# A change to a kernel

A Trainium2 kernel in raw Bass. Each change is traced through the code before it is run; then its result is given, and at the end why.

## The inputs

From the reference program:

~~~python
kernel_name = 'mk_audio_tower_d1_tok_audfeat4096_r4_644864'
~~~

The reference program's inputs, by name, type and shape:

~~~text
x: float32 [16, 64, 2048]
L0_tok_conv_in_w: float32 [128, 64, 7]
L0_tok_dw_w: float32 [128, 1, 5]
L0_tok_dw_b: float32 [128]
L0_tok_pw_w: float32 [128, 128, 1]
L0_tok_gn1_w: float32 [128]
L0_tok_gn1_b: float32 [128]
L0_tok_gn2_w: float32 [128]
L0_tok_gn2_b: float32 [128]
L0_attn_w_qa: float32 [1024, 384]
L0_attn_g_qa: float32 [384]
L0_attn_w_qb: float32 [384, 6144]
L0_attn_w_kva: float32 [1024, 192]
L0_attn_g_kva: float32 [128]
L0_attn_w_kvb: float32 [128, 8192]
L0_attn_w_o: float32 [4096, 1024]
L0_ffn_W_base: float32 [1024, 1024]
L0_ffn_b_base: float32 [1024]
L0_ffn_W_router: float32 [8, 1024]
L0_ffn_A: float32 [8, 16, 1024]
L0_ffn_B: float32 [8, 1024, 16]
~~~

## The kernel

This version passes the check below. Parts that the changes do not touch are left out, as marked.

~~~python
from contextlib import ExitStack
import concourse.bass as bass
from concourse import mybir
F32 = mybir.dt.float32
F16 = mybir.dt.float16
I32 = mybir.dt.int32
ALU = mybir.AluOpType
ACT = mybir.ActivationFunctionType
AX = mybir.AxisListType
B, CI, T, CH = 16, 64, 2048, 128
TAPS, PAD, DW_TAPS, DW_PAD = 7, 3, 5, 2
XW = T + 2 * PAD
PAIRS = (TAPS + 1) // 2
D = T // 2
P = 128
KT = D // P
QR, KVR, RD, NH = 384, 128, 64, 32
QT = QR // P
QK = RD + 128
TOK = B * CH
CHUNK = 512
HEADS = 4
GROUPS = NH // HEADS
QUAD = 4
QUADS = B // QUAD
ROUNDS = GROUPS * QUADS
RAW_Q, RAW_K, RAW_V, RAW_O, RAW_R = 0, QR, QR + P, QR + 2 * P, QR + 2 * P + D
# ... lines 28 to 37 left out
QC_S, KC_S = 2.0**6, 2.0**6
KR_S, QRO_S = 2.0**7, 2.0**7
WP_S, WR_S, M_S = 2.0**9, 2.0**8, 2.0**10
QP_S = QC_S * WP_S / 2.0**7
PR_S = 2.0**12
O_S = 2.0**8
# ... lines 44 to 60 left out
def wait_apart(eng, passed, *waits):
    for sem, value in waits:
        eng.wait_ge(sem, value)
    eng.sem_inc(passed, 1)
class Chain:
    def __init__(self, eng, sem, batch, per, passed=None):
        self.eng, self.sem, self.base, self.per, self.n = eng, sem, batch * per, per, 0
        self.passed = passed
    def __call__(self, ins, apart=True):
        self.n += 1
        assert self.n <= self.per
        ins.then_inc(self.sem, 1)
        if self.n < self.per and apart:
            if self.passed:
                wait_apart(self.eng, self.passed, (self.sem, self.base + self.n))
            else:
                self.eng.wait_ge(self.sem, self.base + self.n)
# ... lines 78 to 83 left out
def token_phase(nc, keep, raw_loaded, x_d, wc_d, wqk_d, pw_d, rows_d, params_d, consts_d, heads_d):
    AHEAD, MID, HID, PROJ, TAIL = -2, 1, 2, 3, 4
    LAST = B - 1
    with ExitStack() as ctx:
        def sb(name, shape, dt=F32):
            return ctx.enter_context(nc.sbuf_tensor(name, shape, dt))
        def pb(name):
            return ctx.enter_context(nc.psum_tensor(name, [P, CHUNK], F32))
        def sem(name):
            return ctx.enter_context(nc.semaphore(name))
        x_f = keep["wide0"]
        x_h = [keep["wide1"][:, :].bitcast(F16)[:, i * XW:(i + 1) * XW] for i in range(2)]
        x_l = [sb(f"x_l{i}", [P, XW], F16) for i in range(2)]
# ... lines 97 to 99 left out
        dw_h, dw_l = sb("dw_h", [P, D], F16), sb("dw_l", [P, D], F16)
        hid = sb("hid", [P, D])
        ht_h, ht_l = sb("ht_h", [P, D], F16), sb("ht_l", [P, D], F16)
        q_g, k_g, k_n = sb("q_g", [P, QR]), sb("k_g", [P, KVR]), sb("k_n", [P, KVR])
        diag = sb("diag", [P, P])
        kr_a, kr_b, kr2 = sb("kr_a", [P, RD]), sb("kr_b", [P, RD]), sb("kr2", [P, 2 * RD])
# ... lines 106 to 112 left out
        junk = sb("junk", [P, QR], F16)
        ss, rv, ry, rt, nrm, rinv = (sb(n, [P, 2]) for n in ("ss", "rv", "ry", "rt", "nrm", "rinv"))
        conv_ps = [pb("conv_ps0"), pb("conv_ps1")]
        stat_ps, turn_ps = pb("stat_ps"), pb("turn_ps")
        pw_ps = [pb("pw_ps0"), pb("pw_ps1")]
        q_ps, kv_ps = pb("q_ps"), pb("kv_ps")
        raw = {n: keep["resid"][:, (B - 6) * D + at:(B - 6) * D + at + width] for n, at, width in (
# ... lines 120 to 126 stand in the diff
         st1_ready, st2_ready, stat_done, s_copied, gn_step, gelu1_done, dw_step, dw_hi, dw_lo, pw_done,
         bn2_done, gelu2_done, bn3_step, ln_step, hid_done, ht_done, ht_hi, ht_lo, proj_done, ss_done,
         rms_step, rinv_done, q_taken, diag_done, kn_done, kr_step, tail1_done, tail2_done, t1_hi, t1_lo,
         kc_hi, kc_lo, t2_hi, t2_lo) = (sem(n) for n in (
             "pool_passed dve_passed zeroed zeroed_x x_loaded x_hi x_lo conv_done y1_copied bn1_done "
             "st1_ready st2_ready stat_done s_copied gn_step gelu1_done dw_step dw_hi dw_lo pw_done "
             "bn2_done gelu2_done bn3_step ln_step hid_done ht_done ht_hi ht_lo proj_done ss_done "
# ... lines 134 to 137 left out
        params, gains, resid = keep["params"], keep["gains"], keep["resid"]
        ident = keep["consts"][:, 0:P]
        cos, sin = keep["consts"][:, P:P + RD], keep["consts"][:, P + RD:P + 2 * RD]
# ... lines 141 to 148 left out
        def need(eng, sem, value, most):
            if isinstance(value, int):
# ... lines 151 to 153 left out
            eng.wait_ge(sem, value)
        @block.sync
        def _(sp):
            def load(b):
                sp.dma_start(x_f[0:CI, PAD:PAD + T], x_d[bass.ds(b, 1), :, :].rearrange("a c t -> (a c) t")
                             ).then_inc(x_loaded, 16)
                sp.dma_start(x_f[CI:P, PAD - 1:PAD - 1 + T],
                             x_d[bass.ds(b, 1), :, :].rearrange("a c t -> (a c) t")).then_inc(x_loaded, 16)
            sp.dma_start(raw["wc"], wc_d).then_inc(w_loaded["wc"], 16)
            sp.wait_ge(zeroed_x, 2)
            load(0)
            sp.dma_start(keep["params"][:, :], params_d).then_inc(w_loaded["params"], 16)
            sp.dma_start(raw["pw"], pw_d).then_inc(w_loaded["pw"], 16)
            sp.dma_start(raw["wqk"], wqk_d).then_inc(w_loaded["wqk"], 16)
            sp.dma_start(keep["consts"][:, :], consts_d).then_inc(w_loaded["consts"], 16)
            sp.dma_start(keep["gains"][:, :], rows_d.partition_broadcast(P)).then_inc(w_loaded["gains"], 16)
            with sp.Fori(1, B) as b:
                sp.wait_ge(x_hi, b)
                sp.wait_ge(x_lo, b)
                load(b)
            sp.wait_ge(x_hi, B)
            sp.wait_ge(x_lo, B)
            sp.dma_start(keep["wide0"][:, 0:RAW], heads_d[0, :, :]).then_inc(raw_loaded[0], 16)
            sp.wait_ge(conv_done, 4 * B)
            sp.dma_start(keep["wide1"][:, 0:RAW], heads_d[1, :, :]).then_inc(raw_loaded[1], 16)
        @block.scalar
        def _(act):
            scales = {"wc": CW_S, "pw": PW_S, "wqk": AW_S}
            def weights_high(n, at=slice(None)):
                act.wait_ge(w_loaded[n], 16)
                act.activation(keep[f"{n}_h"][:, at], raw[n][:, at], ACT.Copy, scale=scales[n]
                               ).then_inc(w_hi[n], 1)
            def x_high(b, p):
                act.wait_ge(x_loaded, b * 32 + 32)
                need(act, conv_done, b * 4 - 4, 4 * B)
                act.activation(x_h[p][:, :], x_f[:, :], ACT.Copy).then_inc(x_hi, 1)
            def copy_y1(i, p, c):
# ... lines 191 to 193 left out
                act.activation(y1[p][:, c * CHUNK:(c + 1) * CHUNK], conv_ps[c % 2][:, :], ACT.Copy
                               ).then_inc(y1_copied, 1)
                if isinstance(i, int) and i == 1:
                    weights_high("wqk", QUARTERS[c])
            def hidden_high(b, hf):
                act.wait_ge(ht_done, b * 2 + (hf + 1))
                if hf == 0:
                    need(act, proj_done, b, B)
                act.activation(ht_h[:, hf * CHUNK:(hf + 1) * CHUNK], turn_ps[:, :], ACT.Copy,
                               scale=LN_S).then_inc(ht_hi, 1)
# ... lines 204 to 212 stand in the diff
                    x_high(1, 1)
                if ok(PROJ):
                    hidden_high(i - PROJ, 0)
                if ok(0):
                    copy_y1(i, p, 1)
                if ok(PROJ):
# ... lines 219 to 226 left out
                if ok(HID):
                    b = i - HID
                    act.wait_ge(gn_step, i * GN_STEPS)
                    for hf in range(2):
                        act.activation(resid[:, bass.ds(b * D + hf * CHUNK, CHUNK)], pw_ps[hf][:, :],
                                       ACT.Gelu, bias=c12[:, 3:4], scale=c12[:, 2:3]).then_inc(gelu2_done, 1)
                if ok(TAIL):
                    b = i - TAIL
                    act.wait_ge(kn_done, b + 1)
                    act.activation(keep["kc_h"][:, bass.ds(b * P, P)], k_n[:, :], ACT.Copy, scale=KC_S
# ... lines 237 to 239 left out
                if ok(TAIL):
                    b = i - TAIL
                    act.wait_ge(tail1_done, b + 1)
                    act.activation(keep["qct_h"][:, :, bass.ds(b * P, P)],
                                   turn_ps[:, 0:QR].rearrange("p (k n) -> p k n", k=QT),
                                   ACT.Copy, scale=QC_S).then_inc(t1_hi, 1)
                    act.activation(keep["kct_h"][:, bass.ds(b * P, P)], turn_ps[:, QR:QR + P],
                                   ACT.Copy, scale=KC_S).then_inc(t1_hi, 1)
                if ok(MID):
# ... lines 249 to 251 left out
                    act.activation(dw_h[:, :], dw[:, :], ACT.Copy, scale=DW_S).then_inc(dw_hi, 1)
# ... lines 253 to 279 left out
        def _(pool):
# ... lines 281 to 284 left out
            pool.memset(keep["mean_mat"][:, :], 1.0 / P).then_inc(zeroed, 1)
# ... lines 286 to 288 left out
            def group_norms(i):
                waits = [(s_copied, i)]
                if not isinstance(i, int) or i >= 2:
                    waits.append((gelu1_done, i - MID if not isinstance(i, int) else min(i - MID, B)))
                if not isinstance(i, int) or i >= 3:
                    waits.append((gelu2_done, i * 2 - 2 * HID))
                wait_apart(pool, pool_passed, *waits)
# ... lines 296 to 306 left out
            def latent_scales(b):
                waits = [(ss_done, b * 2 + 2)]
                if not isinstance(b, int) or b >= 1:
                    waits.append((rinv_done, b))
                wait_apart(pool, pool_passed, *waits)
# ... lines 312 to 318 left out
            def layer_norm(b):
                waits = [(bn3_step, b * 3 + 3)]
                if not isinstance(b, int) or b >= 1:
                    waits.append((hid_done, b))
                wait_apart(pool, pool_passed, *waits)
# ... lines 324 to 341 left out
            pool.wait_ge(w_loaded["params"], 16)
            pipeline(pool, body, AHEAD, lags, TAIL)
        @block.vector
        def _(dve):
            dve.memset(x_f[:, 0:PAD], 0.0).then_inc(zeroed_x, 1)
            dve.memset(x_f[:, PAD - 1 + T:], 0.0).then_inc(zeroed_x, 1)
            def low(out, src, scale, high, done):
                dve.scalar_tensor_tensor(out=out, in0=src, scalar=scale, in1=high, op0=ALU.mult,
                                         op1=ALU.subtract).then_inc(done, 1)
# ... lines 351 to 353 left out
            def stats1(i, p, c):
                dve.wait_ge(y1_copied, i * 4 + (c + 1))
                dve.bn_stats(bn1[:, c, :], y1[p][:, c * CHUNK:(c + 1) * CHUNK]).then_inc(bn1_done, 1)
# ... lines 357 to 363 left out
            def tap(b, k):
                if k == 0:
                    dve.wait_ge(gelu1_done, b + 1)
                    need(dve, dw_lo, b, B)
                    dve.tensor_scalar(dw[:, :], g1[:, 0:2 * D:2], params[:, 0:1], params[:, 5:6],
                                      ALU.mult, ALU.add).then_inc(dw_step, 1)
                else:
                    dve.wait_ge(dw_step, b * DW_TAPS + k)
                    dve.scalar_tensor_tensor(out=dw[:, :], in0=g1[:, k:k + 2 * D - 1:2],
                                             scalar=params[:, k:k + 1], in1=dw[:, :],
                                             op0=ALU.mult, op1=ALU.add).then_inc(dw_step, 1)
# ... lines 375 to 378 left out
            def take_latents(b):
# ... lines 380 to 387 left out
                dve.tensor_tensor(kr_a[:, :], kv_ps[:, KVR:KVR + RD], cos, ALU.mult).then_inc(kr_step, 1)
# ... lines 389 to 398 left out
            def latent_norms(b):
# ... lines 400 to 406 left out
                dve.tensor_scalar(diag[:, :], ident, rinv[:, 0:1], None, ALU.mult).then_inc(diag_done, 1)
                dve.tensor_scalar(k_n[:, :], k_g[:, :], rinv[:, 1:2], None, ALU.mult).then_inc(kn_done, 1)
            def body(i, p, ok):
# ... lines 410 to 414 left out
                if isinstance(i, int) and i == 2:
                    for n in ("consts", "gains"):
                        dve.wait_ge(w_loaded[n], 16)
# ... lines 418 to 449 left out
                if ok(HID):
# ... lines 451 to 455 left out
                    waits = [(bn3_step, b * 3 + 2)]
                    if not isinstance(b, int) or b >= 1:
                        waits.append((ln_step, b * LN_STEPS))
                    wait_apart(dve, dve_passed, *waits)
# ... lines 460 to 463 left out
                if ok(0):
                    stats1(i, p, 3)
                    waits = [(bn1_done, i * 4 + 4)]
                    if not isinstance(i, int) or i >= 1:
                        waits.append((stat_done, i))
                    wait_apart(dve, dve_passed, *waits)
# ... lines 470 to 493 left out
            dve.wait_ge(w_loaded["params"], 16)
            pipeline(dve, body, -1, lags, TAIL)
        @block.tensor
        def _(pe):
# ... lines 498 to 543 left out
            def body(i, p, ok):
# ... lines 545 to 547 left out
                if isinstance(i, int) and i == 3:
                    pe.wait_ge(w_lo["wqk"], 4)
                    pe.wait_ge(w_loaded["consts"], 16)
# ... lines 551 to 570 left out
                if ok(TAIL):
# ... lines 572 to 578 left out
                    pe.transpose(turn_ps[:, QR:QR + P], k_n[:, :], ident).then_inc(tail1_done, 1)
                if ok(PROJ):
                    project(i - PROJ, 1)
                if ok(TAIL):
# ... lines 583 to 585 left out
                    pe.transpose(turn_ps[:, 0:P], kr2[:, :], ident).then_inc(tail2_done, 1)
# ... lines 587 to 596 left out
class Round:
    def __init__(self, eng, t, parity=None):
        self.eng, self.t, self.known, self.kept = eng, t, isinstance(t, int), {}
        self.parity = t % 2 if self.known else parity
    def held(self, name, value, most):
        if name not in self.kept:
            self.kept[name] = fresh(self.eng, value, most)
        return self.kept[name]
    @property
    def slot(self):
        return self.held("slot", self.t * QUAD, ROUNDS * QUAD)
    @property
    def group(self):
        return self.held("group", self.t // QUADS, GROUPS)
    @property
    def side(self):
        return self.held("side", (self.t // QUADS) % 2, 1)
    @property
    def tok(self):
        return self.held("tok", (self.t % QUADS) * (QUAD * P), TOK - QUAD * P)
    @property
    def half(self):
        if self.parity is not None:
            return self.parity * (HEADS * CHUNK)
        return self.held("half", (self.t % 2) * (HEADS * CHUNK), HEADS * CHUNK)
    @property
    def place(self):
        return self.held("place", self.t % HEADS, HEADS - 1)
def attention_phase(nc, keep, raw_loaded, heads_d):
    with ExitStack() as ctx:
        def sb(name, shape, dt=F32):
            return ctx.enter_context(nc.sbuf_tensor(name, shape, dt))
        def pb(name, dt=F32):
            return ctx.enter_context(nc.psum_tensor(name, [P, CHUNK], dt))
        def sem(name):
            return ctx.enter_context(nc.semaphore(name))
        raws = [keep["wide0"], keep["wide1"]]
        wp_h, wp_l = sb("wp_h", [P, 2, QT, HEADS, P], F16), sb("wp_l", [P, 2, QT, HEADS, P], F16)
# ... lines 635 to 657 stand in the diff
        EXP_SCALE = QK ** -0.5 / (QP_S * KC_S)
        block = ctx.enter_context(nc.Block())
        def rounds(eng, start, body):
            def run(t, more, parity=None):
                def at(k):
                    if isinstance(t, int) and not 0 <= t + k < ROUNDS:
                        return None
                    return Round(eng, t + k if k else t, parity if k == 0 or parity is None else 1 - parity)
                body(at(-1), at(0), at(1), more)
            start()
            run(0, True)
            with eng.Fori(1, ROUNDS - HEADS - 2, 2) as t:
                run(t, True, 1)
                run(t + 1, True, 0)
            run(ROUNDS - HEADS - 1, True)
            with eng.Fori(ROUNDS - HEADS, ROUNDS - 1) as t:
                run(t, False)
# ... lines 675 to 686 stand in the diff
                act.activation(out, src, ACT.Copy, scale=scale).then_inc(done, 1)
            def prod_high(h, p, sd, k, part, bank, fresh):
                act.wait_ge(prod_done, h * 3 + part + 1)
                if part == 0:
                    high(wp_h[:, bass.ds(sd, 1), :, bass.ds(k, 1), :].rearrange("p a t k n -> p (a t) (k n)"),
                         bank[:, 0:QR].rearrange("p (t n) -> p t n", t=QT), WP_S, prod_hi)
                    if not fresh:
                        act.wait_ge(rope_done, h * 4 - 15)
                    high(wr_h[:, bass.ds(sd, 1), :, bass.ds(k * RD, RD)].rearrange("p a t n -> p (a t) n"),
                         raws[p][:, RAW_R:RAW].rearrange("p (t n) -> p t n", t=QT), WR_S, wr_hi)
                else:
                    if not fresh:
                        act.wait_ge(out_done, h * 8 - 31)
                    high(m_h[:, bass.ds((sd * HEADS + k) * D + (part - 1) * CHUNK, CHUNK)], bank[:, :],
                         M_S, prod_hi)
            def query_high(r, j, bank=qp_ps):
                act.wait_ge(qp_done, r.slot + (j + 1))
                if not r.known or r.t >= 2:
                    act.wait_ge(s_done, r.slot - 4)
                high(qp_h[:, bass.ds(r.half + j * CHUNK, CHUNK)], bank[:, :],
                     QP_S / (QC_S * WP_S), qp_hi)
            def rope_high(s):
# ... lines 709 to 715 stand in the diff
            def start():
                for h in range(HEADS):
                    for part in range(3):
                        prod_high(h, h % 2, 0, h, part, start_banks[(3 * h + part) % 4], True)
# ... lines 720 to 726 stand in the diff
                    act.wait_ge(prod_done, now.t * 3 + 3 * HEADS)
                    act.wait_ge(wr_lo, now.t + HEADS)
                    load(now.t + HEADS + 1, 1 - now.parity)
                for j in range(QUAD):
# ... lines 731 to 755 stand in the diff
            def low(out, src, scale, high, done):
                dve.scalar_tensor_tensor(out=out, in0=src, scalar=scale, in1=high, op0=ALU.mult,
                                         op1=ALU.subtract).then_inc(done, 1)
            def prod_low(h, p, sd, k, part, bank):
                dve.wait_ge(prod_hi, h * 3 + part + 1)
                if part == 0:
                    at = (slice(None), bass.ds(sd, 1), slice(None), bass.ds(k, 1), slice(None))
                    low(wp_l[at].rearrange("p a t k n -> p (a t) (k n)"),
                        bank[:, 0:QR].rearrange("p (t n) -> p t n", t=QT), WP_S,
                        wp_h[at].rearrange("p a t k n -> p (a t) (k n)"), prod_lo)
                    dve.wait_ge(wr_hi, h + 1)
                    at = (slice(None), bass.ds(sd, 1), slice(None), bass.ds(k * RD, RD))
                    low(wr_l[at].rearrange("p a t n -> p (a t) n"),
                        raws[p][:, RAW_R:RAW].rearrange("p (t n) -> p t n", t=QT), WR_S,
                        wr_h[at].rearrange("p a t n -> p (a t) n"), wr_lo)
                else:
                    at = bass.ds((sd * HEADS + k) * D + (part - 1) * CHUNK, CHUNK)
                    low(m_l[:, at], bank[:, :], M_S, m_h[:, at], prod_lo)
            def query_low(r, j, bank=qp_ps):
                dve.wait_ge(qp_hi, r.slot + (j + 1))
                at = bass.ds(r.half + j * CHUNK, CHUNK)
                low(qp_l[:, at], bank[:, :], QP_S / (QC_S * WP_S), qp_h[:, at], qp_lo)
# ... lines 778 to 783 stand in the diff
                dve.tensor_tensor(rb[:, :, 0:HR], x[:, :, HR:RD],
                                  sin[:, None, 0:HR].broadcast_to([P, HEADS, HR]), ALU.mult
                                  ).then_inc(rot_step, 1)
                dve.tensor_tensor(rb[:, :, HR:RD], x[:, :, 0:HR],
# ... lines 788 to 799 stand in the diff
                dve.scalar_tensor_tensor(out=resid[:, at], in0=out_ps[hf][:, :], scalar=1.0 / (O_S * M_S),
                                         in1=resid[:, at], op0=ALU.mult, op1=ALU.add).then_inc(out_added, 1)
            def start():
# ... lines 803 to 809 stand in the diff
                for j in range(QUAD):
                    s = now.slot + j
                    dve.wait_ge(s_done, s + 1)
                    dve.tensor_reduce(mx[:, :], s_ps[:, :].rearrange("p (h n) -> p h n", h=HEADS), AX.X,
                                      ALU.max).then_inc(max_step, 1)
                    dve.wait_ge(max_step, s * 2 + 1)
                    if before or j:
                        dve.wait_ge(exp_done, s * 4)
                    dve.tensor_scalar(nmx[:, :], mx[:, :], -EXP_SCALE, None, ALU.mult).then_inc(max_step, 1)
                    if after or j < QUAD - 1:
                        rotate(s + 1)
                    dve.wait_ge(exp_done, s * 4 + 4)
                    dve.reciprocal(rrec[:, :], rsum[:, :]).then_inc(norm_step, 1)
                    dve.wait_ge(norm_step, s * 2 + 1)
                    dve.tensor_tensor(prob[:, :, :], prob[:, :, :],
                                      rrec[:, :, None].broadcast_to([P, HEADS, P]), ALU.mult
                                      ).then_inc(norm_step, 1)
# ... lines 827 to 845 stand in the diff
                    dve.wait_ge(out_added, ROUNDS * 8)
            rounds(dve, start, body)
        @block.tensor
        def _(pe):
            def products(h, p, part, bank, free):
                raw = raws[p]
                if part == 0:
                    pe.wait_ge(raw_loaded[p], (h - p) * 8 + 16)
                if not isinstance(free, int) or free > 0:
# ... lines 855 to 859 left out
                else:
                    at = RAW_O + (part - 1) * CHUNK
                    last = pe.matmul(bank[:, :], raw[:, RAW_V:RAW_V + P], raw[:, at:at + CHUNK],
                                     start=True, stop=True)
                last.then_inc(prod_done, 1)
            def queries(r, j, bank=qp_ps, free=0):
                pe.wait_ge(prod_lo, r.group * (3 * HEADS) + (3 * j + 1))
                if not r.known or r.t or j > free:
                    pe.wait_ge(qp_lo, r.slot + (j - free))
                side, tok = fresh(pe, r.side, 1), fresh(pe, r.tok, TOK - QUAD * P)
                n = 0
                for w, q in ((wp_h, qct_h), (wp_l, qct_h), (wp_h, qct_l)):
                    for k in range(QT):
                        last = pe.matmul(bank[:, :],
                                         w[:, bass.ds(side, 1), k, j, :].rearrange("p a n -> p (a n)"),
                                         q[:, k, bass.ds(tok, CHUNK)], start=n == 0, stop=n == 3 * QT - 1)
                        n += 1
                last.then_inc(qp_done, 1)
            def rope(r, j):
                if j == 0:
                    pe.wait_ge(wr_lo, r.group * HEADS + HEADS)
                if not r.known or r.t or j:
                    pe.wait_ge(rot_step, r.slot * 4 + (4 * j - 1))
                side, tok = fresh(pe, r.side, 1), fresh(pe, r.tok, TOK - QUAD * P)
# ... lines 884 to 901 left out
            def scores(r, j, operands):
# ... lines 903 to 905 left out
                if not r.known or r.t or j:
                    pe.wait_ge(exp_done, r.slot * 4 + 4 * j)
                out = [s_ps[:, h * P:(h + 1) * P] for h in range(HEADS)]
# ... lines 909 to 912 left out
                pe.wait_ge(zt_turned, r.slot * 16 + (16 * j + 16))
                for h in range(HEADS):
                    pe.matmul(out[h], zt[:, h, :], rope_h, start=False, stop=False)
                    last = pe.matmul(out[h], zt[:, h, :], rope_l, start=False, stop=h == HEADS - 1)
                last.then_inc(s_done, 1)
            def outputs(r, j):
                pe.wait_ge(o_lo, r.slot + (j + 1))
                if j == 0:
                    pe.wait_ge(prod_lo, r.group * (3 * HEADS) + 3 * HEADS)
                side = fresh(pe, r.side, 1)
                for hf in range(2):
                    if not r.known or r.t or j:
                        pe.wait_ge(out_added, r.slot * 2 + (j * 2 + hf - 1))
                    for h in range(HEADS):
                        at = bass.ds(side * (HEADS * D) + (h * D + hf * CHUNK), CHUNK)
                        pe.matmul(out_ps[hf][:, :], ot_h[:, h, :], m_h[:, at], start=h == 0, stop=False)
                        pe.matmul(out_ps[hf][:, :], ot_h[:, h, :], m_l[:, at], start=False, stop=False)
                        last = pe.matmul(out_ps[hf][:, :], ot_l[:, h, :], m_h[:, at], start=False,
                                         stop=h == HEADS - 1)
                    last.then_inc(out_done, 1)
            def start():
# ... lines 934 to 940 stand in the diff
                for j in range(QUAD):
                    s = now.slot + j
                    scores(now, j, operands)
                    if after or j < QUAD - 1:
                        if j < QUAD - 1:
                            rope(now, j + 1)
                        else:
                            rope(after, 0)
                    if before or j:
                        if j:
# ... lines 951 to 973 stand in the diff
def ffn_phase(nc, keep, wb_d, ha_d, lb_d, bias_d, out_d):
    with ExitStack() as ctx:
        def sb(name, shape, dt=F32):
            return ctx.enter_context(nc.sbuf_tensor(name, shape, dt))
        def pb(name):
            return ctx.enter_context(nc.psum_tensor(name, [P, CHUNK], F32))
        def sem(name):
            return ctx.enter_context(nc.semaphore(name))
        stage = sb("stage", [P, KT, D])
        raw_ha, raw_lb = sb("raw_ha", [P, KT * HA]), sb("raw_lb", [P, D])
        wb_h, wb_l = sb("wb_h", [P, KT, D], F16), sb("wb_l", [P, KT, D], F16)
        ha_h, ha_l = sb("ha_h", [P, KT, HA], F16), sb("ha_l", [P, KT, HA], F16)
        lb_h, lb_l = sb("lb_h", [P, D], F16), sb("lb_l", [P, D], F16)
        bias = sb("bias", [P, D])
        hid = sb("hid2", [P, D])
        ht_h = [sb(f"fht_h{i}", [P, D], F16) for i in range(2)]
        ht_l = [sb(f"fht_l{i}", [P, D], F16) for i in range(2)]
# ... lines 991 to 1000 left out
        hwt_h, hwt_l = sb("hwt_h", [P, P], F16), sb("hwt_l", [P, P], F16)
        turn_ps = [pb("fturn0"), pb("fturn1")]
        ha_ps, hwt_ps = pb("ha_ps"), pb("hwt_ps")
        out_ps = [[pb(f"fout{i}{j}") for j in range(2)] for i in range(2)]
        (pool_passed, dve_passed, filled, powered, ln_step, coef, hid_done, biased, ht_done, ht_hi, ht_lo, ha_done, route_step, ex_done, hw_done,
         hwt_done, hwt_hi, hwt_lo, out_done, result_done, split_hi, split_lo, small_hi, small_lo) = (
            sem(n) for n in (
                "fpool_passed fdve_passed filled fpowered fln_step fcoef fhid_done biased fht_done fht_hi fht_lo ha_done route_step ex_done "
                "hw_done hwt_done hwt_hi hwt_lo fout_done result_done split_hi split_lo small_hi small_lo").split())
        stage_loaded = [sem(f"stage_loaded{k}") for k in range(KT)]
        small_loaded = [sem(f"small_loaded{i}") for i in range(3)]
        stored = [sem(f"stored{i}") for i in range(2)]
# ... lines 1013 to 1015 left out
        resid, ident = keep["resid"], keep["consts"][:, 0:P]
# ... lines 1017 to 1019 left out
        def _(sp):
            sp.dma_start(raw_ha[:, :], ha_d).then_inc(small_loaded[0], 16)
            for k in range(KT):
                sp.dma_start(stage[:, k, :], wb_d[:, k, :]).then_inc(stage_loaded[k], 16)
                if k == 3:
                    sp.dma_start(bias[:, :], bias_d.partition_broadcast(P)).then_inc(small_loaded[2], 16)
            sp.dma_start(raw_lb[:, :], lb_d).then_inc(small_loaded[1], 16)
            def store(b, p):
                sp.wait_ge(result_done, b * 2 + 2)
# ... lines 1029 to 1033 left out
            for p in range(2):
                sp.wait_ge(stored[p], B // 2 * 16)
        @block.scalar
        def _(act):
# ... lines 1038 to 1040 left out
            def split_weights(tiles):
                for k in tiles:
                    act.wait_ge(stage_loaded[k], 16)
                    act.activation(wb_h[:, k, :], stage[:, k, :], ACT.Copy, scale=AW_S).then_inc(split_hi, 1)
            def body(i, p, ok):
# ... lines 1046 to 1055 left out
                if ok(0):
# ... lines 1057 to 1059 left out
                    act.activation(hwt_h[:, :], hwt_ps[:, 0:P], ACT.Copy, scale=HW_S * UN).then_inc(hwt_hi, 1)
                if ok(-1):
                    for hf in range(2):
                        act.wait_ge(ht_done, i * 2 + hf + 3)
                        act.activation(ht_h[1 - p][:, hf * CHUNK:(hf + 1) * CHUNK], turn_ps[hf][:, :],
                                       ACT.Copy, scale=LN_S).then_inc(ht_hi, 1)
                if isinstance(i, int) and i == -1:
                    split_weights(range(EARLY, KT))
                    act.wait_ge(small_loaded[1], 16)
                    act.activation(lb_h[:, :], raw_lb[:, :], ACT.Copy, scale=LB_S).then_inc(small_hi, 1)
# ... lines 1070 to 1072 left out
        def _(pool):
            def body(i, p, ok):
                later = not isinstance(i, int)
                if ok(0):
# ... lines 1077 to 1085 left out
                    at = bass.ds(i * D, D)
                    pool.tensor_tensor(resid[:, at], resid[:, at], bias[:, :], ALU.add).then_inc(biased, 1)
# ... lines 1088 to 1091 left out
        def _(dve):
            def low(out, src, scale, high, done):
                dve.scalar_tensor_tensor(out=out, in0=src, scalar=scale, in1=high, op0=ALU.mult,
                                         op1=ALU.subtract).then_inc(done, 1)
# ... lines 1096 to 1101 left out
            def body(i, p, ok):
# ... lines 1103 to 1149 left out
                if ok(0):
# ... lines 1151 to 1153 left out
                    for hf in range(2):
                        dve.wait_ge(out_done, i * 2 + hf + 1)
                        dve.scalar_tensor_tensor(out=result[p][:, hf * CHUNK:(hf + 1) * CHUNK],
                                                 in0=out_ps[p][hf][:, :], scalar=UN,
                                                 in1=resid[:, bass.ds(i * D + hf * CHUNK, CHUNK)],
                                                 op0=ALU.mult, op1=ALU.add).then_inc(result_done, 1)
# ... lines 1160 to 1164 left out
        def _(pe):
            def body(i, p, ok):
                later = not isinstance(i, int)
                if ok(0):
# ... lines 1169 to 1191 left out
                    pe.transpose(hwt_ps[:, 0:P], hw[:, :, :].rearrange("p e r -> p (e r)"), ident
                                 ).then_inc(hwt_done, 1)
                    base(1, range(KT // 2, KT))
                if ok(-1):
                    pe.wait_ge(hid_done, i + 2)
                    for hf in range(2):
                        if later or i >= 0:
                            pe.wait_ge(ht_lo, i * 2 + hf + 1)
                        for k in range(4):
                            last = pe.transpose(turn_ps[hf][:, k * P:(k + 1) * P],
                                                hid[:, (4 * hf + k) * P:(4 * hf + k + 1) * P], ident)
                        last.then_inc(ht_done, 1)
                if ok(0):
# ... lines 1205 to 1207 left out
                    for hf in range(2):
                        sl = slice(hf * CHUNK, (hf + 1) * CHUNK)
                        pe.matmul(out_ps[p][hf][:, :], hwt_h[:, :], lb_h[:, sl], start=False, stop=False)
                        pe.matmul(out_ps[p][hf][:, :], hwt_h[:, :], lb_l[:, sl], start=False, stop=False)
                        pe.matmul(out_ps[p][hf][:, :], hwt_l[:, :], lb_h[:, sl], start=False, stop=True
                                  ).then_inc(out_done, 1)
            pe.wait_ge(small_lo, 1)
            pipeline(pe, body, -1, [-1, 0], 2)
def build(nc, x_d, wc_d, pw_d, wqk_d, rows_d, params_d, consts_d, heads_d, wb_d, ha_d, lb_d, bias_d, out_d):
    nc.disable_value_cache = True
    with ExitStack() as whole:
# ... lines 1219 to 1225 stand in the diff
            keep.update(make(first_two, [(f"wide{i}", (P, XW), F32) for i in range(2)]))
            raw_loaded = [first_two.enter_context(nc.semaphore(f"raw_loaded{i}")) for i in range(2)]
            with ExitStack() as first:
                keep.update(make(first, [
                    ("params", (P, 10), F32), ("gains", (P, QR + KVR), F32),
                    ("wc_h", (P, PAIRS * CH), F16), ("wc_l", (P, PAIRS * CH), F16),
                    ("pw_h", (P, CH), F16), ("pw_l", (P, CH), F16),
                    ("wqk_h", (P, KT * (QR + KVR + RD)), F16), ("wqk_l", (P, KT * (QR + KVR + RD)), F16)]))
# ... lines 1234 to 1238 left out
def rotary_tables(np):
    inv_freq = 1.0 / np.float32(10000.0) ** (np.arange(0, RD, 2, dtype=np.float32) / np.float32(RD))
# ... lines 1241 to 1243 left out
def kernel(**inputs):
# ... lines 1245 to 1251 left out
    wqk = wqk.reshape(KT, P, QR + KVR + RD).transpose(1, 0, 2).reshape(P, -1)
# ... lines 1253 to 1272 left out
    args = [nc.dram_tensor(n, v.shape, mybir.dt.from_np(v.dtype), kind="ExternalInput").ap()
            for n, v in arrays.items()]
    args.append(nc.dram_tensor("tower_out", (B, CH, D), F32, kind="ExternalOutput").ap())
# ... lines 1276 to 1278 left out
~~~

## The check

Each version is built for the chip and then run in the instruction-level simulator with its race detector on. The run must end, and the outputs must be finite and agree with the reference within bounds. A version can fail by a data race, a semaphore race, a deadlock, NaN or inf, wrong values, a read of memory that it has not written, or a refusal by the build. The simulator fills memory that was never written with NaN and refuses most reads of bytes that still belong to an earlier tile.

## Change 1, to the kernel above

~~~diff
--- before.py
+++ after.py
@@ -120,7 +120,6 @@
             ("wc", 0, PAIRS * CH), ("pw", PAIRS * CH, CH), ("wqk", PAIRS * CH + CH, KT * (QR + KVR + RD)))}
         w_loaded = {n: sem(f"{n}_loaded") for n in ("wc", "pw", "wqk", "consts", "params", "gains")}
         w_hi, w_lo = {n: sem(f"{n}_hi") for n in raw}, {n: sem(f"{n}_lo") for n in raw}
-        ident_done = sem("ident_done")
         quarter = KT * (QR + KVR + RD) // 4
         QUARTERS = [slice(k * quarter, (k + 1) * quarter) for k in range(4)]
         (pool_passed, dve_passed, zeroed, zeroed_x, x_loaded, x_hi, x_lo, conv_done, y1_copied, bn1_done,
@@ -204,9 +203,6 @@
             def body(i, p, ok):
                 if isinstance(i, int) and i == 0:
                     weights_high("pw")
-                if isinstance(i, int) and i == 2:
-                    act.wait_ge(w_loaded["consts"], 16)
-                    act.activation(keep["ident_h"][:, :], ident, ACT.Copy).then_inc(ident_done, 1)
                 if ok(0):
                     copy_y1(i, p, 0)
                 if isinstance(i, int) and i == 0:
@@ -635,23 +631,24 @@
         wr_h, wr_l = sb("wr_h", [P, 2, QT, HEADS * RD], F16), sb("wr_l", [P, 2, QT, HEADS * RD], F16)
         m_h, m_l = sb("m_h", [P, 2 * HEADS * D], F16), sb("m_l", [P, 2 * HEADS * D], F16)
         qp_h, qp_l = sb("qp_h", [P, 2 * HEADS * CHUNK], F16), sb("qp_l", [P, 2 * HEADS * CHUNK], F16)
-        ra, rb, rz = (sb(n, [P, HEADS, RD]) for n in ("ra", "rb", "rz"))
+        ra, rb = (sb(n, [P, HEADS, RD]) for n in ("ra", "rb"))
         z = sb("z", [P, HEADS, 2 * RD], F16)
         zt = sb("zt", [P, HEADS, P], F16)
         prob = sb("prob", [P, HEADS, P])
-        pt_h, pt_l = sb("pt_h", [P, CHUNK], F16), sb("pt_l", [P, CHUNK], F16)
+        p_h, p_l = sb("p_h", [P, CHUNK], F16), sb("p_l", [P, CHUNK], F16)
+        pt_h, pt_l = sb("pt_h", [P, HEADS, P], F16), sb("pt_l", [P, HEADS, P], F16)
         ot_h, ot_l = sb("ot_h", [P, HEADS, P], F16), sb("ot_l", [P, HEADS, P], F16)
         mx, nmx, rsum, rrec = (sb(n, [P, HEADS]) for n in ("mx", "nmx", "rsum", "rrec"))
         qp_ps, prod_ps, rope_ps = pb("qp_ps"), pb("prod_ps"), pb("rope_ps")
-        s_ps, pt_ps, out_ps = pb("s_ps"), pb("pt_ps"), [pb("out_ps0"), pb("out_ps1")]
+        s_ps, av_ps, out_ps = pb("s_ps"), pb("av_ps"), [pb("out_ps0"), pb("out_ps1")]
         start_banks = [prod_ps, s_ps, *out_ps]
         (prod_done, prod_hi, prod_lo, wr_hi, wr_lo, qp_done, qp_hi, qp_lo, rope_done, rot_step,
-         z_hi, z_lo, zt_turned, sp_passed, s_done, max_step, exp_done, norm_step, pt_done, pt_hi, pt_lo,
+         z_hi, z_lo, zt_turned, sp_passed, s_done, max_step, exp_done, norm_step, p_hi, p_lo, hi_turned, lo_turned,
          av_done, o_hi, o_lo, out_done, out_added) = (sem(n) for n in (
              "prod_done prod_hi prod_lo wr_hi wr_lo qp_done qp_hi qp_lo rope_done rot_step "
-             "z_hi z_lo zt_turned sp_passed s_done max_step exp_done norm_step pt_done pt_hi pt_lo "
+             "z_hi z_lo zt_turned sp_passed s_done max_step exp_done norm_step p_hi p_lo hi_turned lo_turned "
              "av_done o_hi o_lo out_done out_added").split())
-        resid, ident, ident_h = keep["resid"], keep["consts"][:, 0:P], keep["ident_h"]
+        resid = keep["resid"]
         cos, sin = keep["consts"][:, P:P + RD], keep["consts"][:, P + RD:P + 2 * RD]
         qct_h, qct_l, kct_h, kct_l = keep["qct_h"], keep["qct_l"], keep["kct_h"], keep["kct_l"]
         kc_h, kc_l, kr_h, kr_l = keep["kc_h"], keep["kc_l"], keep["kr_h"], keep["kr_l"]
@@ -675,12 +672,26 @@
             run(ROUNDS - 1, False)
         @block.sync
         def _(sp):
-            sp.wait_ge(z_lo, 1)
-            sp.dma_start_transpose(zt[:, :, :], z[:, :, :].rearrange("p h n -> p (h n)")).then_inc(zt_turned, 16)
-            with sp.Fori(1, ROUNDS * QUAD) as s:
-                wait_apart(sp, sp_passed, (z_lo, s + 1), (s_done, s))
+            def turn_rope(s):
+                waits = [(z_lo, s + 1)]
+                if not isinstance(s, int) or s >= 1:
+                    waits.append((s_done, s))
+                wait_apart(sp, sp_passed, *waits)
                 sp.dma_start_transpose(zt[:, :, :], z[:, :, :].rearrange("p h n -> p (h n)")
                                        ).then_inc(zt_turned, 16)
+            def turn_prob(s):
+                waits = [(p_hi, s + 1)]
+                if not isinstance(s, int) or s >= 1:
+                    waits.append((av_done, s))
+                wait_apart(sp, sp_passed, *waits)
+                sp.dma_start_transpose(pt_h[:, :, :], p_h[:, :]).then_inc(hi_turned, 16)
+                wait_apart(sp, sp_passed, (p_lo, s + 1))
+                sp.dma_start_transpose(pt_l[:, :, :], p_l[:, :]).then_inc(lo_turned, 16)
+            turn_rope(0)
+            turn_prob(0)
+            with sp.Fori(1, ROUNDS * QUAD) as s:
+                turn_rope(s)
+                turn_prob(s)
         @block.scalar
         def _(act):
             def high(out, src, scale, done):
@@ -709,7 +720,7 @@
                 act.wait_ge(rot_step, s * 4 + 4)
                 if not isinstance(s, int) or s >= 1:
                     act.wait_ge(zt_turned, s * 16)
-                high(z[:, :, 0:RD], rz[:, :, :], QRO_S / (QC_S * WR_S), z_hi)
+                high(z[:, :, 0:RD], ra[:, :, :], QRO_S / (QC_S * WR_S), z_hi)
             def load(h, p):
                 act.dma_start(raws[p][:, 0:RAW], heads_d[bass.ds(h, 1), :, :].rearrange("a p n -> (a p) n")
                               ).then_inc(raw_loaded[p], 16)
@@ -720,7 +731,7 @@
                     if h < HEADS - 1:
                         act.wait_ge(wr_lo, h + 1)
                         load(h + 2, h % 2)
-                    query_high(Round(act, 0), h, (qp_ps, pt_ps)[h % 2])
+                    query_high(Round(act, 0), h, (qp_ps, av_ps)[h % 2])
                 rope_high(0)
             def body(before, now, after, more):
                 if more and (not now.known or now.t + HEADS + 1 < NH):
@@ -731,25 +742,25 @@
                     s = now.slot + j
                     act.wait_ge(max_step, s * 2 + 2)
                     if before or j:
-                        act.wait_ge(pt_done, s)
+                        act.wait_ge(p_lo, s)
                     for h in range(HEADS):
                         act.activation(prob[:, h, :], s_ps[:, h * P:(h + 1) * P], ACT.Exp,
                                        bias=nmx[:, h:h + 1], scale=EXP_SCALE,
                                        accum_out=rsum[:, h:h + 1]).then_inc(exp_done, 1)
                     if after or j < QUAD - 1:
                         rope_high(s + 1)
-                    act.wait_ge(pt_done, s + 1)
+                    act.wait_ge(norm_step, s * 2 + 2)
                     if before or j:
-                        act.wait_ge(av_done, s)
-                    high(pt_h[:, :], pt_ps[:, :], PR_S, pt_hi)
+                        act.wait_ge(hi_turned, s * 16)
+                    high(p_h[:, :], prob[:, :, :].rearrange("p h n -> p (h n)"), PR_S, p_hi)
                     if after:
                         query_high(after, j)
+                    if more and j:
+                        prod_high(now.t + HEADS, now.parity, now.side * -1 + 1, now.place, j - 1, prod_ps, False)
                     act.wait_ge(av_done, s + 1)
                     if before or j:
                         act.wait_ge(out_done, s * 2)
-                    high(ot_h[:, :, :].rearrange("p h n -> p (h n)"), pt_ps[:, :], O_S / (PR_S * KC_S), o_hi)
-                    if more and j:
-                        prod_high(now.t + HEADS, now.parity, now.side * -1 + 1, now.place, j - 1, prod_ps, False)
+                    high(ot_h[:, :, :].rearrange("p h n -> p (h n)"), av_ps[:, :], O_S / (PR_S * KC_S), o_hi)
             rounds(act, start, body)
         @block.vector
         def _(dve):
@@ -778,6 +789,8 @@
             HR = RD // 2
             def rotate(s):
                 dve.wait_ge(rope_done, s + 1)
+                if not isinstance(s, int) or s >= 1:
+                    dve.wait_ge(z_lo, s)
                 x = rope_ps[:, 0:HEADS * RD].rearrange("p (h n) -> p h n", h=HEADS)
                 dve.tensor_tensor(ra[:, :, :], x, cos[:, None, :].broadcast_to([P, HEADS, RD]), ALU.mult
                                   ).then_inc(rot_step, 1)
@@ -788,12 +801,10 @@
                                   sin[:, None, HR:RD].broadcast_to([P, HEADS, HR]), ALU.mult
                                   ).then_inc(rot_step, 1)
                 dve.wait_ge(rot_step, s * 4 + 3)
-                if not isinstance(s, int) or s >= 1:
-                    dve.wait_ge(z_hi, s)
-                dve.tensor_tensor(rz[:, :, :], ra[:, :, :], rb[:, :, :], ALU.add).then_inc(rot_step, 1)
+                dve.tensor_tensor(ra[:, :, :], ra[:, :, :], rb[:, :, :], ALU.add).then_inc(rot_step, 1)
             def rope_low(s):
                 dve.wait_ge(z_hi, s + 1)
-                low(z[:, :, RD:2 * RD], rz[:, :, :], QRO_S / (QC_S * WR_S), z[:, :, 0:RD], z_lo)
+                low(z[:, :, RD:2 * RD], ra[:, :, :], QRO_S / (QC_S * WR_S), z[:, :, 0:RD], z_lo)
             def add_out(r, j, hf):
                 dve.wait_ge(out_done, r.slot * 2 + (j * 2 + hf + 1))
                 at = bass.ds(r.tok * (D // P) + (j * D + hf * CHUNK), CHUNK)
@@ -803,7 +814,7 @@
                 for h in range(HEADS):
                     for part in range(3):
                         prod_low(h, h % 2, 0, h, part, start_banks[(3 * h + part) % 4])
-                    query_low(Round(dve, 0), h, (qp_ps, pt_ps)[h % 2])
+                    query_low(Round(dve, 0), h, (qp_ps, av_ps)[h % 2])
                 rotate(0)
                 rope_low(0)
             def body(before, now, after, more):
@@ -827,19 +838,21 @@
                     behind = (now, j - 1) if j else (before, QUAD - 1)
                     if behind[0]:
                         add_out(*behind, 0)
+                    dve.wait_ge(p_hi, s + 1)
+                    if before or j:
+                        dve.wait_ge(lo_turned, s * 16)
+                    low(p_l[:, :], prob[:, :, :].rearrange("p h n -> p (h n)"), PR_S, p_h[:, :], p_lo)
                     if after or j < QUAD - 1:
                         rope_low(s + 1)
                     if behind[0]:
                         add_out(*behind, 1)
-                    dve.wait_ge(pt_hi, s + 1)
-                    low(pt_l[:, :], pt_ps[:, :], PR_S, pt_h[:, :], pt_lo)
                     if after:
                         query_low(after, j)
-                    dve.wait_ge(o_hi, s + 1)
-                    low(ot_l[:, :, :].rearrange("p h n -> p (h n)"), pt_ps[:, :], O_S / (PR_S * KC_S),
-                        ot_h[:, :, :].rearrange("p h n -> p (h n)"), o_lo)
                     if more and j:
                         prod_low(now.t + HEADS, now.parity, now.side * -1 + 1, now.place, j - 1, prod_ps)
+                    dve.wait_ge(o_hi, s + 1)
+                    low(ot_l[:, :, :].rearrange("p h n -> p (h n)"), av_ps[:, :], O_S / (PR_S * KC_S),
+                        ot_h[:, :, :].rearrange("p h n -> p (h n)"), o_lo)
                 if not after:
                     for hf in range(2):
                         add_out(now, QUAD - 1, hf)
@@ -934,7 +947,7 @@
                 for h in range(HEADS):
                     for part in range(3):
                         products(h, h % 2, part, start_banks[(3 * h + part) % 4], 3 * h + part - 3)
-                    queries(Round(pe, 0), h, (qp_ps, pt_ps)[h % 2], 1)
+                    queries(Round(pe, 0), h, (qp_ps, av_ps)[h % 2], 1)
                 rope(Round(pe, 0), 0)
             def body(before, now, after, more):
                 operands = score_operands(now, 0)
@@ -951,23 +964,21 @@
                             outputs(now, j - 1)
                         else:
                             outputs(before, QUAD - 1)
-                    pe.wait_ge(norm_step, s * 2 + 2)
-                    if before or j:
-                        pe.wait_ge(o_lo, s)
-                    for h in range(HEADS):
-                        turned = pe.transpose(pt_ps[:, h * P:(h + 1) * P], prob[:, h, :], ident)
-                    turned.then_inc(pt_done, 1)
                     if after:
                         queries(after, j)
                     if j < QUAD - 1:
                         operands = score_operands(now, j + 1)
-                    pe.wait_ge(pt_lo, s + 1)
-                    at = bass.ds(now.tok + j * P, P)
-                    pe.matmul(pt_ps[:, :], kc_h[:, at], pt_h[:, :], start=True, stop=False)
-                    pe.matmul(pt_ps[:, :], kc_l[:, at], pt_h[:, :], start=False, stop=False)
-                    pe.matmul(pt_ps[:, :], kc_h[:, at], pt_l[:, :], start=False, stop=True).then_inc(av_done, 1)
                     if more and j:
                         products(now.t + HEADS, now.parity, j - 1, prod_ps, (now.t + HEADS) * 3 + (j - 1))
+                    if before or j:
+                        pe.wait_ge(o_lo, s)
+                    at = bass.ds(now.tok + j * P, P)
+                    probs_h, probs_l = (pt[:, :, :].rearrange("p h n -> p (h n)") for pt in (pt_h, pt_l))
+                    pe.wait_ge(hi_turned, s * 16 + 16)
+                    pe.matmul(av_ps[:, :], kc_h[:, at], probs_h, start=True, stop=False)
+                    pe.matmul(av_ps[:, :], kc_l[:, at], probs_h, start=False, stop=False)
+                    pe.wait_ge(lo_turned, s * 16 + 16)
+                    pe.matmul(av_ps[:, :], kc_h[:, at], probs_l, start=False, stop=True).then_inc(av_done, 1)
                 if not after:
                     outputs(now, QUAD - 1)
             rounds(pe, start, body)
@@ -1219,7 +1230,7 @@
         def make(ctx, shapes):
             return {n: ctx.enter_context(nc.sbuf_tensor(n, list(s), dt)) for n, s, dt in shapes}
         keep = make(whole, [("resid", (P, B * D), F32), ("consts", (P, P + 2 * RD), F32),
-                            ("ident_h", (P, P), F16), ("mean_mat", (P, P), F32)])
+                            ("mean_mat", (P, P), F32)])
         with ExitStack() as first_two:
             latents = [("qct", (P, QT, TOK)), ("kct", (P, TOK)), ("kc", (P, TOK)), ("kr", (P, TOK))]
             keep.update(make(first_two, [(f"{n}_{part}", s, F16) for n, s in latents for part in "hl"]))
~~~

### Trace

1. Hunks in order.
- Token phase: `ident_done` and the Scalar block that filled `keep["ident_h"]` are removed.
- Attention buffers: `rz` removed. `p_h`, `p_l` [P,512] F16 added. `pt_h`, `pt_l` reshaped to [P,4,128] at equal bytes. Bank `pt_ps` becomes `av_ps`.
- Semaphores: `pt_done, pt_hi, pt_lo` become `p_hi, p_lo, hi_turned, lo_turned`. The locals `ident`, `ident_h` are dropped.
- Sync queue: `turn_rope(s)` then `turn_prob(s)` per slot.
- Scalar: rope reads `ra`; p_h is made from `prob`; `prod_high` moves ahead of the output split.
- Vector: `rotate` works in place in `ra`; `p_l` is made before `rope_low`; `prod_low` moves ahead of the `ot_l` write.
- Tensor: transposes of `prob` are gone; products move ahead of the AV matmuls, which wait on the two DMA semaphores.
- `keep` loses `ident_h`.

2. Removed names. Does printed code still use `ident_h`, `ident_done` or attention's `ident`? Token and FFN code define their own `ident` from `consts`; attention's only printed use was the deleted `pe.transpose`. The bodies of `score_operands` and part of `rope` are left out. The Scalar wait on `w_loaded["consts"]` goes too, but the printed Scalar code reads `consts` nowhere else. Tensor and Vector keep their own waits.

3. Space, in bytes per partition.
- Whole kernel: `resid` 65536, `consts` 1024, `mean_mat` 512.
- Latents: qct 24576, and kct, kc, kr 8192 each, giving 49152.
- `wide0/1`: 2 × 8216 = 16432.
- Attention: wp 12288, wr 6144, m 32768, qp 16384, ra+rb 2048, z 1024, zt 1024, prob 2048, p 2048, pt 2048, ot 2048, small 64, giving 79936.
- Total: 67072 + 49152 + 16432 + 79936 = 212592.

The Trainium skill's SBUF page gives 224 − 16 KiB ≈ 208 KiB, about 212,800, so about 200 bytes remain. Rounding each tensor up to 32 bytes adds 64 for the four small ones and 16 for the wide ones: 212672, still inside. Keeping `rz` and `ident_h` would have given 213872, over the limit. It fits narrowly on the printed allocations.

4. Transpose operands. `p_h` is 2-byte, 128 partitions by 512, into SBUF `pt_h` [P,4,128], the form already used for z into zt. The skill's DMA page requires 2-byte data, an SBUF destination, HWDGE and 32-byte alignment. Removed and added sizes before `pt_h` (256, 1024, 2048) are multiples of 32, so alignment residues do not move. The page also warns about two transposing streams in flight. Here every transpose is issued by Sync, hence one stream, and Scalar's `load` is an ordinary DMA.

5. Values. zt[n,h,q] = z[q,h,n] is the existing convention, so pt_h[key,h,q] = p_h[q,h·128+key]. The matmul contracts `kc_h[:, at]` over key, as the old per-head transpose did. The scale PR_S is applied before turning instead of after; `p_l` = prob·PR_S − p_h, and the output scale O_S/(PR_S·KC_S) is unchanged. The arithmetic matches.

6. `p_h`, `prob`, `rsum` reuse.
- Slot 0: Scalar waits `norm_step` 2 and writes p_h (`p_hi` 1). Vector waits `p_hi` 1 and writes p_l (`p_lo` 1).
- Slot 1: exp waits `p_lo` 1. That means p_l has read prob and p_h, and through `p_hi` that p_h has read prob. The p_h write then waits `norm_step` 4 and `hi_turned` 16, so the DMA has read p_h.
- Vector's p_l write waits `lo_turned` 16.
- `rsum`/`rrec`: exp(1) follows `p_lo` 1, which follows `norm_step` 2, so the reciprocal and the multiply of slot 0 are complete.
- Slot 127: waits 127, 256, 2032, with the same relation.

The removed `pt_done` waits are replaced in full.

7. `pt_h`, `pt_l` and `av_ps`.
- `turn_prob(s)` waits `av_done` s before overwriting either; AV(s) waits `hi_turned` and `lo_turned` at 16s+16.
- Only one DMA per semaphore is in flight: hi(s+1) needs `av_done` s+1, which needs both full counts of slot s. Two DMAs therefore cannot mix partial increments.
- Bank `av_ps`: AV(s) waits `o_lo` s, after both Scalar and Vector reads of s−1.
- At s=0 the `o_lo` wait is absent, while start's `query_low` h=3 read this bank. Is that ordered? `queries(after, 0)` precedes AV(0) on Tensor and waits `qp_lo` ≥ 4 + 0, which includes that read; `qp_hi` comes before it. Ordered.

8. `ra` in place. `rotate(s)` now waits `z_lo` s before the first write. `rope_low(s−1)` has then read ra, and it waited on `z_hi` s, so Scalar's read is complete too. Scalar had waited `rot_step` 4s, so the former add has also read rb. The add waits `rot_step` 4s+3, and source and destination are the same elements. Tensor's `rope` waits 4s−1, the third step of s−1, when `rope_ps` is free. Each wait has its writer.

9. z and zt. `rope_high(s)` waits `zt_turned` 16s, and `turn_rope(s)` waits `z_lo` s+1 and `s_done` s; these are the old conditions, with s=0 special-cased.

10. Deadlock, tried at slot s (round t, j=1).
- Tensor: scores(s), rope(s+1), outputs(s−1), queries, products, AV(s).
- Vector: rotate(s+1) needs `rope_done` s+2 (given after scores) and `z_lo` s+1 (previous slot); then normalise, add_out hf0, p_l, rope_low(s+1), add_out hf1, query_low, prod_low, ot_l.
- Scalar: exp, rope_high(s+1), p_h, query_high, prod_high, ot_h.
- Sync: turn_rope(s), turn_prob(s), turn_rope(s+1).

Can Sync's in-order wait for `p_lo` block something p_l needs? p_l needs outputs(s−1) hf0, p_h and `lo_turned` 16s, all earlier. `z_lo` s+2 comes after p_l, and Sync wants it after turn_prob(s). Scalar reaches p_h without AV(s). AV(s) needs products, whose free wait concerns earlier `prod_lo`. No cycle appears.

11. Moved products. In round t, head t+4: `prod_high` for m at j=2 waits `out_done` h·8−31 = 8t+1, supplied by outputs(now,0) hf0 at j=1. At j=1, `rope_done` 4t+1 is past. `wp_h` is overwritten after Scalar's earlier query waits have covered the old group. For t=3, queries(after,3) need `prod_lo` 12+10 = 22; head 7 part 0 is split at j=1. The raw reload waits 3t+12 products and `wr_lo` t+4. Nothing moved ahead of its source.

12. `ot_h` waits `out_done` 2s and `av_done` s+1; `ot_l` follows `o_hi`. Last slot: `after` is None, rope and query work is skipped, and the closing outputs wait `o_lo` 128. Counts meet.

13. Weighing. No fault stands on the printed lines. The riskiest new access is the DMA overwrite of `pt_h`/`pt_l`, closed by `waits.append((av_done, s))`. The residual risk is the space margin of about 200 bytes and a removed name in unprinted lines. The forecast is a pass.

Verdict before the run: it passes the check (chance of passing: 85 in 100).

### Result

The version passed the check. It also gave the right result on a Trainium2 chip.

## Why change 1 passed

A near version failed with a data race:

~~~text
RaceCondition: Serialization hazard (transpose DMA then transpose DMA): the earlier instruction completes at semaphore $179 >= 16 and engine Activation has only waited for $179 >= 0 when the current instruction issues; two descriptor streams (different issuing engines or SWDGE queues) may have crossbar transposes in flight at the same time. On trn2 both complete with status ok while whole source rows can land in the wrong columns of both destinations. Make that engine wait for the value the earlier instruction completes at, its full completion count: a smaller count, or waiting only until the earlier instruction has issued, is not enough.
Earlier instruction:
[cut]
~~~

From that version to this one (the hunks that bear on the fault; one other is left out):

~~~diff
--- before.py
+++ after.py
@@ -673,12 +673,24 @@
         @block.sync
         def _(sp):
-            def turn(s):
-                wait_apart(sp, sp_passed, (p_hi, s + 1), *([] if isinstance(s, int) else [(av_done, s)]))
+            def turn_rope(s):
+                waits = [(z_lo, s + 1)]
+                if not isinstance(s, int) or s >= 1:
+                    waits.append((s_done, s))
+                wait_apart(sp, sp_passed, *waits)
+                sp.dma_start_transpose(zt[:, :, :], z[:, :, :].rearrange("p h n -> p (h n)")
+                                       ).then_inc(zt_turned, 16)
+            def turn_prob(s):
+                waits = [(p_hi, s + 1)]
+                if not isinstance(s, int) or s >= 1:
+                    waits.append((av_done, s))
+                wait_apart(sp, sp_passed, *waits)
                 sp.dma_start_transpose(pt_h[:, :, :], p_h[:, :]).then_inc(hi_turned, 16)
                 wait_apart(sp, sp_passed, (p_lo, s + 1))
                 sp.dma_start_transpose(pt_l[:, :, :], p_l[:, :]).then_inc(lo_turned, 16)
-            turn(0)
+            turn_rope(0)
+            turn_prob(0)
             with sp.Fori(1, ROUNDS * QUAD) as s:
-                turn(s)
+                turn_rope(s)
+                turn_prob(s)
         @block.scalar
         def _(act):
@@ -710,11 +722,4 @@
                     act.wait_ge(zt_turned, s * 16)
                 high(z[:, :, 0:RD], ra[:, :, :], QRO_S / (QC_S * WR_S), z_hi)
-            def turn_rope(s):
-                waits = [(z_lo, s + 1)]
-                if not isinstance(s, int) or s >= 1:
-                    waits.append((s_done, s))
-                wait_apart(act, act_passed, *waits)
-                act.dma_start_transpose(zt[:, :, :], z[:, :, :].rearrange("p h n -> p (h n)")
-                                        ).then_inc(zt_turned, 16)
             def load(h, p):
                 act.dma_start(raws[p][:, 0:RAW], heads_d[bass.ds(h, 1), :, :].rearrange("a p n -> (a p) n")
@@ -729,5 +734,4 @@
                     query_high(Round(act, 0), h, (qp_ps, av_ps)[h % 2])
                 rope_high(0)
-                turn_rope(0)
             def body(before, now, after, more):
                 if more and (not now.known or now.t + HEADS + 1 < NH):
@@ -750,6 +754,4 @@
                         act.wait_ge(hi_turned, s * 16)
                     high(p_h[:, :], prob[:, :, :].rearrange("p h n -> p (h n)"), PR_S, p_hi)
-                    if after or j < QUAD - 1:
-                        turn_rope(s + 1)
                     if after:
                         query_high(after, j)
~~~

The easiest place to break was the crossbar. The change adds two transposes per slot, `pt_h` from `p_h` and `pt_l` from `p_l`, beside the existing one from `z` into `zt`. The rule is on the Trainium skill's DMA page and in the message: two descriptor streams must not both have transposes in flight unless the later waits for the earlier's full completion count.

Here `turn_rope(s)` and `turn_prob(s)` are both issued from `block.sync`, so all transposes belong to one stream. Scalar's only printed DMA, `load`, is an ordinary copy, which the page says needs nothing beside a transpose.

The near version issued the rope transpose with `act.dma_start_transpose` and kept the prob transposes on Sync. Its `turn_rope(s + 1)` waited only `(z_lo, s + 1)` and `(s_done, s)` of its own slot index, not the prob transposes. The message says Activation had waited for $179 only to 0 where 16 was needed. The earlier instruction is cut; it is likely slot 0's `hi_turned` or `lo_turned` transpose against `turn_rope(1)`. Scalar first waits `hi_turned` 16 before the next slot's `p_h`, which comes later, and no printed Scalar line in that diff or here waits `lo_turned`.

Reuse of `pt_h` and `pt_l` is separately held by `waits.append((av_done, s))`.

The trace in hindsight. The forecast was right. Step 4 decided it: "every transpose is issued by Sync, hence one stream", with Scalar's `load` set apart as an ordinary DMA. Step 13 names the `pt_h`/`pt_l` overwrite as the riskiest access; the near version's run points to the stream rule of step 4 instead.

Recounted: 212592 bytes, about 200 spare; `prod_lo` 22; `out_done` 8t+1; last-slot waits 127, 256, 2032; `o_lo` 128.

Step 10's free wait in `products` and step 2's `score_operands` rested partly on left-out lines. The result settles the doubts over the space margin and the removed names: the build accepted both.

To carry over. When a change adds DMA transposes or moves one between issuing engines, list every transpose with its engine. Any two on different engines need the later to wait for the earlier's full completion count, even where their buffers are unrelated.
